# Pacing of the source-row gathers in the edge-filter phase

A Trainium2 kernel in raw Bass, reviewed for correctness before it was run.

## The reference

~~~python
import numpy as np
import jax
import jax.numpy as jnp
def _softmax(x, axis=-1):
    return jax.nn.softmax(x, axis=axis)
def _gelu(x):
    return jax.nn.gelu(x, approximate=True)
def _silu(x):
    return jax.nn.silu(x)
def _sigmoid(x):
    return jax.nn.sigmoid(x)
def _layernorm(x, axis=-1, eps=1e-05):
    m = jnp.mean(x, axis=axis, keepdims=True)
    v = jnp.var(x, axis=axis, keepdims=True)
    return (x - m) / jnp.sqrt(v + eps)
def _scatter_add(tgt, idx, src, axis=0):
    return tgt.at[idx].add(src)
def _segment_sum(src, seg, n):
    return jax.ops.segment_sum(src, seg, n)
kernel_name = 'mk_gnn_resnorm_d2_gnn_r8_9f5202'
def setup_inputs(seed: int=0):
    np.random.seed(seed)
    _w = jnp.asarray
    def _rec_inputs():
        import jax
        import jax.numpy as jnp
        _gk = jax.random.key(seed)
        x = -0.0003713 + 1 * jax.random.normal(jax.random.fold_in(_gk, 1), (6250, 128), jnp.float32)
        src = jax.random.randint(jax.random.fold_in(_gk, 2), (200000,), 0, 6250, jnp.int32)
        dst = jnp.minimum((6250 * jax.random.uniform(jax.random.fold_in(_gk, 3), (200000,)) ** 2.0).astype(jnp.int32), 49999)
        _o = jnp.argsort(dst, stable=True)
        src = src[_o]
        dst = dst[_o]
        edge_attr_128 = jax.random.uniform(jax.random.fold_in(_gk, 12), (200000, 128), jnp.float32, 0.0, 1)
        edge_weight = jax.random.uniform(jax.random.fold_in(_gk, 13), (200000,), jnp.float32, 0.0, 4.99999)
        return (x, src, dst, edge_attr_128, edge_weight)
    x, src, dst, edge_attr_128, edge_weight = _rec_inputs()
    def _L0_gnn_setup():
        import jax, jax.numpy as jnp
        import numpy as np
        N_NODES = 12500
        N_RAND_EDGES = 200000
        D = 128
        def _graph_conv(x, W, b, src, dst, norm_src, norm_dst, n_nodes, act):
            h = x @ W
            m = h[src] * norm_src[:, None]
            agg = jax.ops.segment_sum(m, dst, num_segments=n_nodes)
            out = agg * norm_dst[:, None] + b
            return jax.nn.relu(out) if act else out
        key = jax.random.key(seed)
        k_feat, k_src, k_dst, k_w1, k_w2, k_w3 = jax.random.split(key, 6)
        feats = jax.random.normal(k_feat, (N_NODES, D), dtype=jnp.float32)
        src_r = jax.random.randint(k_src, (N_RAND_EDGES,), 0, N_NODES, dtype=jnp.int64)
        dst_r = jax.random.randint(k_dst, (N_RAND_EDGES,), 0, N_NODES, dtype=jnp.int64)
        loops = jnp.arange(N_NODES, dtype=jnp.int64)
        src = jnp.concatenate([src_r, loops])
        dst = jnp.concatenate([dst_r, loops])
        scale = 1.0 / np.sqrt(D)
        W1 = jax.random.normal(k_w1, (D, D), dtype=jnp.float32) * scale
        W2 = jax.random.normal(k_w2, (D, D), dtype=jnp.float32) * scale
        W3 = jax.random.normal(k_w3, (D, D), dtype=jnp.float32) * scale
        b1 = jnp.zeros((D,), dtype=jnp.float32)
        b2 = jnp.zeros((D,), dtype=jnp.float32)
        b3 = jnp.zeros((D,), dtype=jnp.float32)
        return {'feats': feats, 'W1': W1, 'b1': b1, 'W2': W2, 'b2': b2, 'W3': W3, 'b3': b3, 'src': src, 'dst': dst}
    _L0_gnn_all = _L0_gnn_setup()
    _L0_gnn_in = {k: v for k, v in _L0_gnn_all.items() if k in ('W1', 'b1', 'W2', 'b2', 'W3', 'b3')}
    del _L0_gnn_all
    def _L1_gnn_setup():
        import jax, jax.numpy as jnp
        import numpy as np
        IN_FEATS = 128
        OUT_FEATS = 128
        N_NODES = 2500
        N_EDGES = 80000
        R_MIN, R_MAX = (0.0, 5.0)
        LN2 = 0.6931471805599453
        def ssp(x):
            return jax.nn.softplus(x) - LN2
        key = jax.random.key(seed)
        ks = jax.random.split(key, 12)
        h = jax.random.normal(ks[0], (N_NODES, IN_FEATS), dtype=jnp.float32)
        edge_feat = jax.random.uniform(ks[1], (N_EDGES, IN_FEATS), dtype=jnp.float32)
        dist = jax.random.uniform(ks[2], (N_EDGES,), dtype=jnp.float32) * R_MAX
        src = jax.random.randint(ks[3], (N_EDGES,), 0, N_NODES)
        dst = jax.random.randint(ks[4], (N_EDGES,), 0, N_NODES)
        s = 0.1
        W1 = jax.random.normal(ks[5], (IN_FEATS, IN_FEATS), dtype=jnp.float32) * s
        b1 = jnp.zeros((IN_FEATS,), dtype=jnp.float32)
        W2 = jax.random.normal(ks[6], (IN_FEATS, IN_FEATS), dtype=jnp.float32) * s
        b2 = jnp.zeros((IN_FEATS,), dtype=jnp.float32)
        W3 = jax.random.normal(ks[7], (IN_FEATS, OUT_FEATS), dtype=jnp.float32) * s
        b3 = jnp.zeros((OUT_FEATS,), dtype=jnp.float32)
        return {'h': h, 'edge_feat': edge_feat, 'dist': dist, 'src': src, 'dst': dst, 'W1': W1, 'b1': b1, 'W2': W2, 'b2': b2, 'W3': W3, 'b3': b3}
    _L1_gnn_all = _L1_gnn_setup()
    _L1_gnn_in = {k: v for k, v in _L1_gnn_all.items() if k in ('W1', 'b1', 'W2', 'b2', 'W3', 'b3')}
    del _L1_gnn_all
    return {'x': x, 'src': src, 'dst': dst, 'edge_attr_128': edge_attr_128, 'edge_weight': edge_weight, 'L0_gnn_W1': _L0_gnn_in['W1'], 'L0_gnn_b1': _L0_gnn_in['b1'], 'L0_gnn_W2': _L0_gnn_in['W2'], 'L0_gnn_b2': _L0_gnn_in['b2'], 'L0_gnn_W3': _L0_gnn_in['W3'], 'L0_gnn_b3': _L0_gnn_in['b3'], 'L1_gnn_W1': _L1_gnn_in['W1'], 'L1_gnn_b1': _L1_gnn_in['b1'], 'L1_gnn_W2': _L1_gnn_in['W2'], 'L1_gnn_b2': _L1_gnn_in['b2'], 'L1_gnn_W3': _L1_gnn_in['W3'], 'L1_gnn_b3': _L1_gnn_in['b3']}
def reference(x, src, dst, edge_attr_128, edge_weight, L0_gnn_W1, L0_gnn_b1, L0_gnn_W2, L0_gnn_b2, L0_gnn_W3, L0_gnn_b3, L1_gnn_W1, L1_gnn_b1, L1_gnn_W2, L1_gnn_b2, L1_gnn_W3, L1_gnn_b3):
    import jax
    import jax.numpy as jnp
    def _L0_gnn_ref(feats, W1, b1, W2, b2, W3, b3, src, dst):
        import jax, jax.numpy as jnp
        import numpy as np
        N_NODES = 12500
        N_RAND_EDGES = 200000
        D = 128
        def _graph_conv(x, W, b, src, dst, norm_src, norm_dst, n_nodes, act):
            h = x @ W
            m = h[src] * norm_src[:, None]
            agg = jax.ops.segment_sum(m, dst, num_segments=n_nodes)
            out = agg * norm_dst[:, None] + b
            return jax.nn.relu(out) if act else out
        n = feats.shape[0]
        ones = jnp.ones(src.shape[0], dtype=feats.dtype)
        deg_out = jnp.clip(jax.ops.segment_sum(ones, src, num_segments=n), 1.0)
        deg_in = jnp.clip(jax.ops.segment_sum(ones, dst, num_segments=n), 1.0)
        norm_src = jax.lax.rsqrt(deg_out)[src]
        norm_dst = jax.lax.rsqrt(deg_in)
        h = _graph_conv(feats, W1, b1, src, dst, norm_src, norm_dst, n, act=True)
        h = _graph_conv(h, W2, b2, src, dst, norm_src, norm_dst, n, act=True)
        h = _graph_conv(h, W3, b3, src, dst, norm_src, norm_dst, n, act=False)
        return h
    def _L1_gnn_ref(h, edge_feat, dist, src, dst, W1, b1, W2, b2, W3, b3):
        import jax, jax.numpy as jnp
        import numpy as np
        IN_FEATS = 128
        OUT_FEATS = 128
        N_NODES = 2500
        N_EDGES = 80000
        R_MIN, R_MAX = (0.0, 5.0)
        LN2 = 0.6931471805599453
        def ssp(x):
            return jax.nn.softplus(x) - LN2
        n_nodes = h.shape[0]
        centers = jnp.linspace(R_MIN, R_MAX, IN_FEATS, dtype=jnp.float32)
        delta = (R_MAX - R_MIN) / (IN_FEATS - 1)
        coeff = -0.5 / (delta * delta)
        bf = jnp.exp(coeff * (dist[:, None] - centers[None, :]) ** 2)
        bf = ssp(bf @ W1 + b1)
        bf = ssp(bf @ W2 + b2)
        cut = jnp.where(dist < R_MAX, 0.5 * (jnp.cos(jnp.pi * dist / R_MAX) + 1.0), 0.0)
        msg = h[src] * edge_feat * bf * cut[:, None]
        agg = jax.ops.segment_prod(msg, dst, num_segments=n_nodes)
        out = ssp(agg @ W3 + b3)
        return out
    x = _layernorm(x + _L0_gnn_ref(x, L0_gnn_W1, L0_gnn_b1, L0_gnn_W2, L0_gnn_b2, L0_gnn_W3, L0_gnn_b3, src, dst), axis=-1)
    x = _layernorm(x + _L1_gnn_ref(x, edge_attr_128, edge_weight, src, dst, L1_gnn_W1, L1_gnn_b1, L1_gnn_W2, L1_gnn_b2, L1_gnn_W3, L1_gnn_b3), axis=-1)
    return x
_drawn_inputs = setup_inputs
def setup_inputs(seed=0):
    import zlib
    import numpy as np
    out = dict(_drawn_inputs(seed))
    spreads = {'L0_gnn_b1': (0.0, 0.277),
     'L0_gnn_b2': (0.0, 0.1),
     'L0_gnn_b3': (0.0, 0.1),
     'L1_gnn_b1': (0.0, 0.1),
     'L1_gnn_b2': (0.0, 0.1),
     'L1_gnn_b3': (0.0, 0.1)}
    factors = {'edge_weight': 8.0, 'L0_gnn_W1': 7.991}
    for name, (base, spread) in spreads.items():
        noise = np.random.default_rng([zlib.crc32(name.encode()), seed]).standard_normal(out[name].shape)
        drawn = base * np.exp(spread * noise) if base else spread * noise
        out[name] = jnp.asarray(drawn.astype(out[name].dtype))
    for name, factor in factors.items():
        out[name] = (out[name] * factor).astype(out[name].dtype)
    return out
~~~

## The kernel before

This version failed with a semaphore race:

~~~text
SemaphoreRace: Pool (I-16854) waits for semaphore $172 s_hgat0 >= 16, which can be met by Pool (I-16848) (incremented it to 16) and also by Pool (I-16851) (incremented it to 32): on hardware the wait may pass after either.
~~~

Parts that the change does not touch are left out, as marked.

~~~python
import math
import numpy as np
import concourse.bass as bass
from concourse import mybir
from contextlib import ExitStack
F32 = mybir.dt.float32
BF16 = mybir.dt.bfloat16
F32R = mybir.dt.float32r
I32 = mybir.dt.int32
ALU = mybir.AluOpType
ACT = mybir.ActivationFunctionType
P = 128
N = 6250
E = 200000
D = 128
NT = -(-N // P)
NP = NT * P
CH = -(-E // P)
C4 = 4
BLK = P * C4
STREAMS = 8
SUPER = 4
PBLK = STREAMS * P
TS = SUPER * -(-E // (P * STREAMS * SUPER))
EPP = STREAMS * TS
EP = P * EPP
CT = -(-(EP // P) // P)
GS = 10
IS = 7 * GS
IH = NT * IS
SB = 490
BLOCKS = 16
S = BLOCKS * SB
ITS = S // IS
ST = -(-S // P)
SP_ = ST * P
PARTS = 2
NG7 = 7
RING = 7
WIDE = 2
NEAR = 4
NEARC = NEAR * IS
PADNODE = 8191
SRCBITS = 13
CUTOFF = 5.0
LN2 = 0.6931471805599453
SOFT_MAX = 18.0
EPS = 1e-5
DELTA = CUTOFF / (D - 1)
COEFF = -0.5 / (DELTA * DELTA)
KT = 2 * STREAMS
KW = TS // 2
KL = E - (P - 1) * EPP
SUPERS = TS // SUPER
HGRP = 4
groups = [(a, min(a + HGRP, NT)) for a in range(0, NT, HGRP)]
NG = len(groups)
assert 0 < KL < EPP and KL % SUPER == 0 and KT % 4 == 0 and TS % 2 == 0 and KW <= P
assert CH + N - 1 <= S and BLOCKS * SB == ITS * IS and NT == NG7 * NG7
def gnn(nc, x, src, dst, edge_attr, edge_weight, w1, b1, w2, b2, w3, b3, v1, c1, v2, c2, v3, c3, out):
    scratch = lambda name, shape, dt: nc.dram_tensor(name, shape, dt, kind="Internal").ap()
# ... lines 62 to 69 left out
    ONES_ROW = EP
# ... lines 71 to 73 left out
    with outer:
        sb_in = lambda stack: (lambda name, shape, dt=F32: stack.enter_context(nc.sbuf_tensor(name, shape, dt)))
        sb = sb_in(outer)
        sem = lambda name: outer.enter_context(nc.semaphore(name))
        prep_sems = []
        def psem(name):
            prep_sems.append(nc.alloc_semaphore(name=name))
# ... lines 81 to 99 left out
        psum = outer.enter_context(nc.psum_tensor("psum", [P, 8 * 512], F32))
        banks = [psum[:, 512 * i:512 * i + 512] for i in range(8)]
        x_sb = sb("x_sb", [P, NT, D])
        with ExitStack() as ph:
# ... lines 104 to 126 left out
            RTILES = 9
# ... lines 128 to 159 left out
            RB = [-(-j * 16 * IS // P) for j in range(8)]
# ... lines 161 to 164 left out
            FIRSTS = CT * (2 * P + NT + ST) + 1
# ... lines 166 to 177 left out
            first_hots = []
            for n, at in ((P, 0), (NT, P), (P, P + NT), (ST, 2 * P + NT)):
                first_hots.append(flat[:, CT * at:CT * (at + n)].rearrange("p (c n) -> p c n", n=n))
            TBANKS = 3
            fills = []
# ... lines 183 to 204 left out
            with nc.Block() as block:
# ... lines 206 to 264 left out
                @block.gpsimd
                def _(pool):
                    nc.gpsimd.memset(ones_row[:], 1.0)
                    nc.gpsimd.iota(iota_i, [[1, P]], base=0, channel_multiplier=0)
# ... lines 269 to 272 left out
                    pk_rows = pk_d.rearrange("(c e) -> c e", e=P)
                    pool.wait_ge(s_chunk, 1)
                    pool.wait_ge(s_pks, 16)
                    for j in range(7):
                        if j >= 2:
                            pool.wait_ge(s_hib, j - 1)
                        for t in range(RB[j], RB[j + 1]):
                            pool.indirect_dma_start(out=rows[:, j % 2, t - RB[j], :], out_offset=None, in_=pk_rows,
                                                    in_offset=bass.IndirectOffsetOnAxis(ap=chunk_i[:, t:t + 1], axis=0)
                                                    ).then_inc(s_row[j], 16)
                @block.vector
                def _(dve):
# ... lines 285 to 371 left out
                    def hots(i, u):
                        r, at = u % 2, bass.ds(i * (4 * IS) + u * IS, IS)
                        lo_of = lo_t[:, at].rearrange("p (g s) -> p g s", g=7)
                        nc.vector.tensor_tensor(lo_hot[:, r], lo_of.unsqueeze(2).to_broadcast([P, 7, P, GS]),
                                                rep_lo[:].unsqueeze(1).to_broadcast([P, 7, P, GS]), ALU.is_equal)
                        pairs_of = (NT + 1) // 2
                        nc.vector.tensor_tensor(hi_hot[:, r].rearrange("p s (h a) -> p s h a", a=2),
                                                hi_t[:, at, :].unsqueeze(2).to_broadcast([P, IS, pairs_of, 2]),
                                                rep_hi[:].rearrange("p (h a) -> p h a", a=2).unsqueeze(1).to_broadcast(
                                                    [P, IS, pairs_of, 2]), ALU.is_equal).then_inc(s_hots, 1)
# ... lines 382 to 582 left out
        with ExitStack() as ph:
# ... lines 584 to 622 left out
            LATE = next(t for t in range(NT) if blocks_for(t) == BLOCKS)
            assert NT - 7 < LATE < NT
            PARTS_AT = {7: 0, 8: 1, 10: 2, 12: 3, 14: 4}
            assert all(blocks_for(7 * q + 6) <= b - 1 for b, q in PARTS_AT.items())
            X_AT = {5: 0, 6: 1, 7: 2, 8: 3, 10: 4, 12: 5, 14: 6}
            LEAD = [(0, g) for g in range(5)] + [(1, g) for g in range(5)] + [(0, 5), (0, 6), (1, 5), (1, 6)]
            FIRST_DONE = LEAD.index((0, 6)) + 1
# ... lines 630 to 649 left out
            NORMS = [(7 * q, 7 * q + 7) for q in range(6)] + [(42, LATE), (LATE, NT)]
            CUTS = (0, 35, LATE, NT)
            NORMS_TO = (5, 7, 8)
            STORES = [(7 * q, 7 * q + 7) for q in range(5)] + [(35, LATE), (LATE, NT)]
# ... lines 654 to 658 left out
            with nc.Block() as block:
# ... lines 660 to 707 left out
                @block.gpsimd
                def _(pool):
                    for t in range(NT):
                        pool.indirect_dma_start(out=pairs[:, t, :], out_offset=None, in_=pair_d,
                                                in_offset=bass.IndirectOffsetOnAxis(ap=last_i[:, t:t + 1], axis=0)
                                                ).then_inc(s_pairs, 16)
                    for k in range(1, 4):
                        pool.wait_ge(s_hp, NG7 * k)
                        for t in range(NT):
                            stored = blocks_for(t)
                            if t == 0 or stored != blocks_for(t - 1):
                                for r in range(2):
                                    mine = (BLOCKS * (k - 1) + stored + 1 - r) // 2
                                    pool.wait_ge(s_hst[r], 32 * (mine + 1))
                            pool.indirect_dma_start(out=x_sb[:, t, :], out_offset=None, in_=h_d[0:stored * SB, :],
                                                    in_offset=bass.IndirectOffsetOnAxis(ap=last_i[:, t:t + 1], axis=0)
                                                    ).then_inc(s_xg[t // NG7] if t < LATE else s_xl, 16)
# ... lines 725 to 897 left out
                        dve.wait_ge(s_p1, NG7 * k + q + 1)
                        nc.vector.tensor_tensor(hps[:, 7 * q:7 * q + 7, 1, :], x_sb[:, 7 * q:7 * q + 7, :],
                                                hps_f[:, 7 * q:7 * q + 7, 0, :], ALU.subtract).then_inc(s_hp, 1)
                    def last_rows():
                        dve.wait_ge(s_pairs, 16 * NT)
                        link(nc.vector.tensor_scalar(has_f[:], pairs[:, :, 1], 0.0, None, ALU.is_gt))
                        nc.vector.tensor_scalar(alt_f[:], has_f[:], float(-ONES_ROW), float(ONES_ROW), ALU.mult, ALU.add)
                        link(nc.vector.scalar_tensor_tensor(has_f[:], pairs[:, :, 0], -1.0, has_f[:], ALU.add, ALU.mult))
                        nc.vector.tensor_tensor(last_row[:], has_f[:], alt_f[:], ALU.add)
                    nc.vector.memset(halves[:], 0.5)
                    nc.vector.memset(soft_max[:], SOFT_MAX)
                    nc.vector.tensor_scalar(center[:], pcol[:], -DELTA, None, ALU.mult).then_inc(s_cst, 1)
                    dve.sem_inc(s_scan, 2)
                    def first_bias():
                        dve.wait_ge(s_v, 16 * 4)
                        nc.vector.tensor_scalar(c1_less[:], c1_sb[:], -LN2, None, ALU.add)
                        link(nc.vector.tensor_scalar(c1_turned[:], c1_sb[:], -1.0, SOFT_MAX, ALU.mult, ALU.add))
                    def layer_norm(i):
                        a, b = NORMS[i]
                        q = a // 7
                        dve.wait_ge(s_xr[q % 2], 16 * (q // 2 + 1 + q // 6))
                        gathered(dve, q, 3, b == NT)
                        nc.vector.tensor_tensor(x_sb[:, a:b, :], x_sb[:, a:b, :], x_again[:, q % 2, a - 7 * q:b - 7 * q],
                                                ALU.add).then_inc(s_ln, 1)
                        dve.wait_ge(s_ln, i + 1)
                        if i:
                            dve.wait_ge(s_bn, 2 * i)
                        for t in range(a, b):
                            last = nc.vector.bn_stats(stat[:, t - a, :], x_sb[:, t, :])
                        last.then_inc(s_bn, 1)
                        dve.wait_ge(s_bn, 2 * i + 1)
                        for t in range(a, b):
                            last = nc.vector.bn_aggr(mom[:, t, :], stat[:, t - a, :])
                        last.then_inc(s_bn, 1)
                    def reciprocals(i):
                        a, b = CUTS[i], CUTS[i + 1]
                        dve.wait_ge(s_bn, 2 * NORMS_TO[i])
                        link(nc.vector.tensor_scalar(rstd[:, a:b], mom[:, a:b, 1], EPS, None, ALU.add))
                        nc.vector.reciprocal(rstd[:, a:b], rstd[:, a:b]).then_inc(s_rv, 1)
                    def normalise(i):
                        a, b = STORES[i]
                        dve.wait_ge(s_sd, 1 + (a >= 35) + (a >= LATE))
                        for t in range(a, b):
                            last = nc.vector.tensor_scalar(x_sb[:, t, :], x_sb[:, t, :], mom[:, t, 0:1], rstd[:, t:t + 1],
                                                           ALU.subtract, ALU.mult)
                        last.then_inc(s_x1, 1)
                    scale_h(0, 0)
                    scale_h(0, 1)
                    rest_h(0, 0)
                    widen(0)
                    widen(1)
                    for n in range(3 * BLOCKS):
                        k, b = divmod(n, BLOCKS)
                        if n == 0:
                            clear_carry(0)
                            for q in range(1, NG7):
                                if q + 1 < NG7:
                                    scale_h(0, q + 1)
                                rest_h(0, q)
                                widen(q + 1)
                            first_bias()
                        for g in range(NG7):
                            lead = NG7 * b + g if k and b < 2 else -1
                            if lead in (2, 10):
                                rest_h(k, 5 if b == 0 else 6)
                            if n:
                                widen(NG7 * n + g + 1)
                            if lead == FIRST_DONE:
                                post(At(n - 1), FIRST_DONE)
                            elif g == 0 and n and not (k and b == 1):
                                post(At(n - 1))
                                if b == 0:
                                    clear_carry(k)
                            if n == 1 and g == 1:
                                dve.wait_ge(s_w, 16 * 6)
                            if lead == FIRST_DONE + 1:
                                bias_rows(k, At(n - 1))
                            elif n and g == 1 and not (k and b == 1):
                                bias_rows((n - 1) // BLOCKS, At(n - 1))
                            if lead in (1, 9):
                                scale_h(k, 5 if b == 0 else 6)
                            elif k < 2 and b in PARTS_AT and g == 2:
                                scale_h(k + 1, PARTS_AT[b])
                            elif k < 2 and b == BLOCKS - 1 and 1 <= g <= 5:
                                rest_h(k + 1, g - 1)
                            elif k == 2 and b in PARTS_AT and g == 2:
                                layer_norm(PARTS_AT[b])
                            if n == 4 and g == 3:
                                last_rows()
                            if n == 2 * BLOCKS + 14 and g == 4:
                                dve.wait_ge(s_ln, 5)
                                nc.vector.memset(x_again[:, 0, 6, :], 0.0).then_inc(s_xz, 1)
                            if n == 3 * BLOCKS - 2:
                                if g == 3:
                                    reciprocals(0)
                                elif g >= 5:
                                    normalise(g - 5)
                            if n == 3 * BLOCKS - 1:
                                if 2 <= g <= 4:
                                    normalise(g)
                                elif g == 5:
                                    layer_norm(5)
                    post(At(3 * BLOCKS - 1))
                    bias_rows(2, At(3 * BLOCKS - 1))
                    layer_norm(6)
                    reciprocals(1)
                    normalise(5)
                    layer_norm(7)
                    reciprocals(2)
                    normalise(6)
        with ExitStack() as ph:
            sbt = sb_in(ph)
            U = 4
            Q = 4
            R = 2
            V = 2
            hgat = sbt("hgat", [P, U, STREAMS, D])
            one_b = sbt("one_b", [96, P], BF16)
            c2_b = sbt("c2_b", [96, BLK], BF16)
            c2_hi, c2_mid, c2_lo = (sbt(n, [96, BLK], BF16) for n in ("c2_hi", "c2_mid", "c2_lo"))
            c2_rest = sbt("c2_rest", [96, BLK])
            rows_e = sbt("rows_e", [P, 2, STREAMS, SUPER, D])
            ef = sbt("ef", [P, 2, STREAMS, SUPER, D])
            going = sbt("going", [P, STREAMS, D])
            dist = sbt("dist4", [P, Q, PBLK])
            a1 = sbt("a14", [P, R, PBLK])
            a2 = sbt("a24", [P, V, PBLK])
            by_stream = lambda tile: tile.rearrange("p (s d) -> p s d", d=D)
            fa, fb, fixed = by_stream(a1[:, 0]), by_stream(a2[:, 0]), hgat[:, 0]
            fa_t, fb_t = dist[:, 0], dist[:, 1]
            ct = dist[:, 2:4].rearrange("p q n -> p (q n)")[:, 0:PBLK + 1]
            ps1 = [psum[:, PBLK * r:PBLK * (1 + r)] for r in range(2)]
            ps2 = [psum[:, PBLK * (2 + r):PBLK * (3 + r)] for r in range(2)]
            s_v, s_keep, s_reset, s_run = (sem(n) for n in (
                "s_edge_products", "s_kept_part", "s_reset_part", "s_step_run"))
            s_sq4, s_bas4, s_z14, s_r1, s_e14, s_l14, s_b14 = (sem(n) for n in (
                "s_squared4", "s_basis4", "s_z14", "s_r1", "s_e14", "s_l14", "s_first_softplus"))
            s_z24, s_one, s_r2, s_e24, s_l24, s_g4, s_fin = (sem(n) for n in (
                "s_z24", "s_bias_ready", "s_r2", "s_e24", "s_l24", "s_g4_ready", "s_filter_in_place"))
            s_clear, s_link4 = sem("s_pads_cleared"), sem("s_link4")
            s_di = [sem(f"s_dist4_in{r}") for r in range(Q)]
            s_ei = [sem(f"s_ef4_in{r}") for r in range(2)]
            s_gt = [sem(f"s_hgat{r}") for r in range(U)]
            s_rst = [sem(f"s_run_stored{r}") for r in range(2)]
            s_fab, s_ft, s_ftc, s_ct, s_ctt, s_fg, s_fx, s_fs = (sem(n) for n in (
                "s_factors_ready", "s_factors_turned", "s_factors_copied", "s_carries", "s_carries_turned",
                "s_fix_rows_in", "s_fix_rows_ready", "s_fix_rows_stored"))
            wt_row = wt_d.rearrange("(a b) -> a b", a=1)
            run_rows = run_d[0:EP, :].rearrange("(p s t) d -> p s (t d)", s=STREAMS, t=TS)
            stored_in = lambda r: 16 * len(range(r, SUPERS, 2))
            LASTS = [min(KL - s * TS, TS) // SUPER for s in range(-(-KL // TS))]
            with nc.Block() as block:
                @block.sync
                def _(sp):
                    def store_run(j):
                        sp.wait_ge(s_run, SUPER * (j + 1))
                        sp.dma_start(run_rows[:, :, SUPER * j * D:SUPER * (j + 1) * D],
                                     rows_e[:, j % 2].rearrange("p s t d -> p s (t d)")).then_inc(s_rst[j % 2], 16)
                    def load_dist(f):
                        if f < TS:
                            if f >= Q:
                                sp.wait_ge(s_z14, f - Q + 1)
                            sp.dma_start(dist[:, f % Q], wt_row[:, f * PBLK:(f + 1) * PBLK].to_broadcast([P, PBLK])
                                         ).then_inc(s_di[f % Q], 16)
                    def load_ef(j):
                        if j < SUPERS:
                            if j >= 2:
                                sp.wait_ge(s_fin, SUPER * (j - 1))
                            into = ef[:, j % 2].rearrange("p s t d -> p s (t d)")
                            at = slice(SUPER * j * D, SUPER * (j + 1) * D)
                            for p0, p1 in ((0, 112), (112, P - 1)):
                                sp.dma_start(into[p0:p1], ef_most[p0:p1, :, at]).then_inc(s_ei[j % 2], 16)
                            n = sum(1 for m in LASTS if j < m)
                            of_last = bass.AP(edge_attr.tensor, ((P - 1) * EPP + SUPER * j) * D,
                                              [[EPP * D, 1], [TS * D, n], [1, SUPER * D]])
                            sp.dma_start(into[P - 1:P, 0:n], of_last).then_inc(s_ei[j % 2], 16)
                    for r in range(Q):
                        load_dist(r)
                    sp.wait_ge(s_clear, 1)
                    for j in range(2):
                        load_ef(j)
                    for f in range(TS + 2):
                        load_dist(f + Q)
                        j = f // SUPER - 1
                        if f % SUPER == 2 and 0 <= j < SUPERS - 1:
                            load_ef(j + 2)
                            store_run(j)
                    store_run(SUPERS - 1)
                    for r in range(2):
                        sp.wait_ge(s_rst[r], stored_in(r))
                @block.gpsimd
                def _(pool):
                    for f in range(TS):
                        if f >= U:
                            pool.wait_ge(s_v, f - U + 1)
                        for s in range(STREAMS):
                            at = STREAMS * f + s - 2
                            if at >= 0:
                                pool.wait_ge(s_gt[at // STREAMS % U], 16 * (at // STREAMS // U * STREAMS + at % STREAMS + 1))
                            pool.indirect_dma_start(out=hgat[:, f % U, s, :], out_offset=None, in_=x1_d,
                                                    in_offset=bass.IndirectOffsetOnAxis(ap=edge_src[:, s, f:f + 1], axis=0)
                                                    ).then_inc(s_gt[f % U], 16)
                    pool.wait_ge(s_v, TS)
                    for r in range(2):
                        pool.wait_ge(s_rst[r], stored_in(r))
                    for s in range(STREAMS):
                        pool.indirect_dma_start(out=fixed[:, s, :], out_offset=None, in_=run_d,
                                                in_offset=bass.IndirectOffsetOnAxis(ap=e_row[:, s:s + 1], axis=0)
                                                ).then_inc(s_fg, 16)
                    pool.wait_ge(s_fx, 1)
                    for s in range(STREAMS):
                        pool.indirect_dma_start(out=run_d, out_offset=bass.IndirectOffsetOnAxis(ap=e_row[:, s:s + 1], axis=0),
                                                in_=fixed[:, s, :], in_offset=None).then_inc(s_fs, 16)
                    pool.wait_ge(s_fs, 16 * STREAMS)
                @block.scalar
                def _(act):
                    def square(f):
                        if f < TS:
                            act.wait_ge(s_di[f % Q], 16 * (f // Q + 1))
                            nc.scalar.activation(dist[:, f % Q], dist[:, f % Q], ACT.Square, bias=center[:]
                                                 ).then_inc(s_sq4, 1)
                    def gauss(f):
                        if f < TS:
                            act.wait_ge(s_sq4, f + 1)
                            nc.scalar.activation(dist[:, f % Q], dist[:, f % Q], ACT.Exp, scale=COEFF).then_inc(s_bas4, 1)
                    def rest1(f):
                        if f < TS:
                            act.wait_ge(s_z14, f + 1)
                            if f >= R:
                                act.wait_ge(s_z24, f - R + 1)
                            nc.scalar.activation(a1[:, f % R], ps1[f % 2], ACT.Relu, bias=c1_turned[:], scale=-1.0
                                                 ).then_inc(s_r1, 1)
                    def exp1(f):
                        if f < TS:
                            act.wait_ge(s_r1, f + 1)
                            nc.scalar.activation(a1[:, f % R], a1[:, f % R], ACT.Exp, bias=soft_max[:], scale=-1.0
                                                 ).then_inc(s_e14, 1)
                    def log1(f):
                        if f < TS:
                            act.wait_ge(s_e14, f + 1)
                            nc.scalar.activation(a1[:, f % R], a1[:, f % R], ACT.Ln, bias=halves[:], scale=0.5
                                                 ).then_inc(s_l14, 1)
                    def rest2(f):
                        if f >= 0:
                            act.wait_ge(s_z24, f + 1)
                            if f >= V:
                                act.wait_ge(s_g4, f - V + 1)
                            nc.scalar.activation(a2[:, f % V], ps2[f % 2], ACT.Relu, bias=soft_max[:], scale=-1.0
                                                 ).then_inc(s_r2, 1)
                    def exp2(f):
                        if f >= 0:
                            act.wait_ge(s_r2, f + 1)
                            nc.scalar.activation(a2[:, f % V], a2[:, f % V], ACT.Exp, bias=soft_max[:], scale=-1.0
                                                 ).then_inc(s_e24, 1)
                    def log2(f):
                        if f >= 0:
                            act.wait_ge(s_e24, f + 1)
                            nc.scalar.activation(a2[:, f % V], a2[:, f % V], ACT.Ln, bias=halves[:], scale=0.5
                                                 ).then_inc(s_l24, 1)
                    nc.scalar.preload_act_table_set("natural_log_exp_and_others")
                    for f in range(2):
                        square(f)
                        gauss(f)
                    for n in range(TS + 1):
                        rest1(n)
                        square(n + 2)
                        exp1(n)
                        rest2(n - 1)
                        log1(n)
                        exp2(n - 1)
                        gauss(n + 2)
                        log2(n - 1)
                @block.tensor
                def _(pe):
                    def z1(f):
                        pe.wait_ge(s_bas4, f.value(1, 1))
                        if f.reg is not None or f.const >= 2:
                            pe.wait_ge(s_b14, f.value(1, -1))
                        for a in range(0, PBLK, BLK):
                            last = nc.tensor.matmul(ps1[f.parity()][:, a:a + BLK], v1_sb[:], dist[:, f.ring(Q), a:a + BLK],
                                                    start=True, stop=True)
                        last.then_inc(s_z14, 1)
                    def z2(f):
                        z = ps2[f.parity()]
                        if f.reg is not None or f.const >= 2:
                            pe.wait_ge(s_run, f.value(1, -1))
                        for a in range(0, PBLK, BLK):
                            nc.tensor.matmul(z[:, a:a + BLK], one_b[:], c2_b[:], start=True, stop=False)
                            if a == 0:
                                pe.wait_ge(s_b14, f.value(1, 1))
                            for c in range(C4):
                                at = a + c * P
                                last = nc.tensor.matmul(z[:, at:at + D], a1[:, f.parity(), at:at + P], v2_sb[:],
                                                        start=False, stop=c == C4 - 1)
                        last.then_inc(s_z24, 1)
                    TURNS = (TS - 1 - Q) // Q
                    z1(At(0))
                    pe.wait_ge(s_one, 1)
                    for n in range(Q):
                        z1(At(n + 1))
                        z2(At(n))
                    with pe.Fori(0, TURNS) as it:
                        for h in range(Q):
                            z1(At(Q + h + 1, it, Q))
                            z2(At(Q + h, it, Q))
                    for n in range(Q * (TURNS + 1), TS):
                        if n + 1 < TS:
                            z1(At(n + 1))
                        z2(At(n))
                    pe.wait_ge(s_fab, 2)
                    for f_, of in ((fa, ps1[0]), (fb, ps1[1])):
                        for s in range(STREAMS):
                            last = nc.tensor.transpose(of[:, s * P:(s + 1) * P], f_[:, s, :], ident[:])
                    last.then_inc(s_ft, 1)
                    pe.wait_ge(s_ct, 2)
                    carry_of = ct[:, 0:PBLK].rearrange("d (p s) -> d s p", s=STREAMS)
                    for s in range(STREAMS):
                        last = nc.tensor.transpose(ps2[0][:, s * D:(s + 1) * D], carry_of[:, s, :], ident[:])
                    last.then_inc(s_ctt, 1)
                @block.vector
                def _(dve):
                    links = [0]
                    def link(ins):
                        links[0] += 1
                        ins.then_inc(s_link4, 1)
                        dve.wait_ge(s_link4, links[0])
                    rows_of = lambda f: rows_e[:, f // SUPER % 2, :, f % SUPER, :]
                    all_of = lambda tile, f: tile[:, :, f:f + 1].to_broadcast([P, STREAMS, D])
                    def first_softplus(f):
                        dve.wait_ge(s_l14, f + 1)
                        nc.vector.scalar_tensor_tensor(a1[:, f % R], ps1[f % 2], c1_less[:, 0:1], a1[:, f % R], ALU.add,
                                                       ALU.max).then_inc(s_b14, 1)
                    def larger(f):
                        z = ps2[f % 2]
                        dve.wait_ge(s_l24, f + 1)
                        nc.vector.scalar_tensor_tensor(z, z, -LN2, a2[:, f % V], ALU.add, ALU.max).then_inc(s_g4, 1)
                    def times_ef(f):
                        z, j = by_stream(ps2[f % 2]), f // SUPER
                        dve.wait_ge(s_g4, f + 1)
                        dve.wait_ge(s_ei[j % 2], 48 * (j // 2 + 1))
                        nc.vector.tensor_tensor(z, z, ef[:, j % 2, :, f % SUPER, :], ALU.mult).then_inc(s_fin, 1)
                    def products(f):
                        z = by_stream(ps2[f % 2])
                        dve.wait_ge(s_fin, f + 1)
                        dve.wait_ge(s_gt[f % U], 16 * STREAMS * (f // U + 1))
                        nc.vector.tensor_tensor(z, hgat[:, f % U], z, ALU.mult).then_inc(s_v, 1)
                    def keep(f):
                        if f:
                            dve.wait_ge(s_run, f)
                        nc.vector.tensor_tensor(going[:], rows_of(f - 1 if f else 2 * SUPER - 1), all_of(edge_same, f),
                                                ALU.mult).then_inc(s_keep, 1)
                    def reset(f):
                        dve.wait_ge(s_keep, f + 1)
                        nc.vector.tensor_tensor(going[:], going[:], all_of(edge_first, f), ALU.add).then_inc(s_reset, 1)
                    def run_on(f):
                        j = f // SUPER
                        dve.wait_ge(s_v, f + 1)
                        dve.wait_ge(s_reset, f + 1)
                        if j >= 2 and f % SUPER == 0:
                            dve.wait_ge(s_rst[j % 2], 16 * (j // 2))
                        nc.vector.tensor_tensor(rows_of(f), going[:], by_stream(ps2[f % 2]), ALU.mult).then_inc(s_run, 1)
                    nc.vector.memset(ef[96:P].rearrange("p r s t d -> p (r s t d)"), 1.0).then_inc(s_clear, 1)
                    nc.vector.memset(one_b[:], 1.0)
                    nc.vector.memset(c2_b[:], 0.0)
                    nc.vector.memset(rows_of(2 * SUPER - 1), 0.0)
                    link(nc.vector.tensor_copy(c2_hi[:], c2_all[0:96, :]))
                    link(nc.vector.tensor_tensor(c2_rest[:], c2_all[0:96, :], c2_hi[:], ALU.subtract))
                    link(nc.vector.tensor_copy(c2_mid[:], c2_rest[:]))
                    link(nc.vector.tensor_tensor(c2_rest[:], c2_rest[:], c2_mid[:], ALU.subtract))
                    link(nc.vector.tensor_copy(c2_lo[:], c2_rest[:]))
                    for p, part in ((0, c2_hi), (32, c2_mid), (64, c2_lo)):
                        last = nc.vector.tensor_copy(c2_b[p:p + 1, :], part[p:p + 1, :])
                    last.then_inc(s_one, 1)
                    first_softplus(0)
                    keep(0)
                    for f in range(TS):
                        if f + 1 < TS:
                            first_softplus(f + 1)
                        reset(f)
                        larger(f)
                        times_ef(f)
                        products(f)
                        run_on(f)
                        if f + 1 < TS:
                            keep(f + 1)
                    last = rows_of(TS - 1)
                    of_part = lambda tile: tile[:].unsqueeze(2).to_broadcast([P, STREAMS, D])
                    dve.wait_ge(s_run, TS)
                    nc.vector.tensor_tensor(fa, last, of_part(part_same), ALU.mult).then_inc(s_fab, 1)
                    link(nc.vector.tensor_tensor(fb, last, of_part(part_new), ALU.mult))
                    nc.vector.tensor_tensor(fb, fb, of_part(part_one), ALU.add).then_inc(s_fab, 1)
                    nc.vector.memset(ct[:, 0:1], 1.0).then_inc(s_ct, 1)
                    dve.wait_ge(s_ft, 1)
                    in_order = lambda tile: tile.rearrange("d (p s) -> d s p", s=STREAMS)
# ... lines 1292 to 1298 left out
        with ExitStack() as ph:
# ... lines 1300 to 1307 left out
            ZB = 4
# ... lines 1309 to 1318 left out
            with nc.Block() as block:
# ... lines 1320 to 1332 left out
                @block.gpsimd
                def _(pool):
                    for g, (a, b) in enumerate(groups):
                        for t in range(a, b):
                            pool.indirect_dma_start(out=prod[:, t, :], out_offset=None, in_=run_d,
                                                    in_offset=bass.IndirectOffsetOnAxis(ap=last_row[:, t:t + 1], axis=0)
                                                    ).then_inc(s_pg[g], 16)
# ... lines 1340 to 1435 left out
_INS = ["x", "src", "dst", "edge_attr_128", "edge_weight",
        "L0_gnn_W1", "L0_gnn_b1", "L0_gnn_W2", "L0_gnn_b2", "L0_gnn_W3", "L0_gnn_b3",
        "L1_gnn_W1", "L1_gnn_b1", "L1_gnn_W2", "L1_gnn_b2", "L1_gnn_W3", "L1_gnn_b3"]
def kernel(**inputs):
# ... lines 1440 to 1443 left out
    for name in _INS:
        a = np.ascontiguousarray(inputs[name])
        arrays[f"in_{name}"] = a
        args.append(nc.dram_tensor(f"in_{name}", a.shape, mybir.dt.from_np(a.dtype), kind="ExternalInput").ap())
    res = nc.dram_tensor("out_x", (N, D), F32, kind="ExternalOutput").ap()
# ... lines 1449 to 1452 left out
~~~

## The change

The edge phase gathers eight 128-row blocks of `x1_d` per step into a four-slot ring, `hgat`, issued from the Pool queue. Previously each gather waited for the gather two places before it, on the gathers' own semaphores. Now Pool issues all eight gathers of a step together. It is paced once per step by the vector engine's release of the slot (`s_v`) and by the tensor engine's progress through the second filter product (`s_z24`).

~~~diff
--- before.py
+++ after.py
@@ -1089,12 +1089,10 @@
                 def _(pool):
                     for f in range(TS):
                         if f >= U:
                             pool.wait_ge(s_v, f - U + 1)
+                            pool.wait_ge(s_z24, f - 2)
                         for s in range(STREAMS):
-                            at = STREAMS * f + s - 2
-                            if at >= 0:
-                                pool.wait_ge(s_gt[at // STREAMS % U], 16 * (at // STREAMS // U * STREAMS + at % STREAMS + 1))
                             pool.indirect_dma_start(out=hgat[:, f % U, s, :], out_offset=None, in_=x1_d,
                                                     in_offset=bass.IndirectOffsetOnAxis(ap=edge_src[:, s, f:f + 1], axis=0)
                                                     ).then_inc(s_gt[f % U], 16)
                     pool.wait_ge(s_v, TS)
~~~

## The check

The check is the build for the chip, then a run in the instruction-level simulator with its race detector on. The run must end, and the outputs must be finite and agree with the reference within bounds. The ways it can end:

A. it passes
B. a data race: two accesses to the same memory (SBUF, PSUM or DRAM) that nothing orders, a PSUM bank conflict among them
C. a semaphore race: a wait that different increments can meet, or an increment or clear that is not ordered with a wait and can change what the wait sees
D. deadlock or hang: instructions wait on each other for ever, whether the build finds the cycle, the simulator stops, or the run times out
E. NaN or inf turns up in an output or on the way
F. wrong values: finite, but they differ from the reference by more than the check allows
G. a read of memory that was never written or still holds another tile's data, or an access out of bounds
H. the build refuses the kernel: no space, an operand or instruction that the hardware rules do not allow, or a check of the builder such as low-precision accumulation
I. the chip stops the program with an error

## The review, before the run

**Semaphore of the old failure, `s_gt[r]`.** The partial waits on it (16, 32, ...) are gone from Pool. The only wait left is in `products`: `dve.wait_ge(s_gt[f % U], 16 * STREAMS * (f // U + 1))`.
- Each step adds 8 × 16 = 128 to its slot's semaphore, so the wait asks for the whole of every step issued on that slot. All eight transfers must have landed, whatever their order. The Trainium skill's "DMA: Bandwidth & Descriptors" says that only the full count means that the data has landed.
- The next increments of that semaphore come from step f+4. Pool issues it after `pool.wait_ge(s_v, f - U + 1)`, which for step f+4 is `s_v >= f+1`. `products(f)` makes that increment after its own `s_gt` wait, so no later gather can fill in the count. The last value is 49 × 128 = 6272.

**The ring `hgat`.** Gather f overwrites slot f % 4, last read by `products(f-4)`, which raises `s_v` to f-3, the value awaited. The write-after-write against gather f-4 is ordered through `s_gt`, DVE and `s_v`. The removed waits were not needed for this.

**The new wait, `pool.wait_ge(s_z24, f - 2)`.** `z2(g)` raises `s_z24` to g+1, so this asks for `z2(f-3)`. Only PE increments it, by one, in program order, so no two unordered increments can meet the wait. The values run from 2 (f=4) to 193 (f=195).
- PE makes 196 increments: TS = 196 and TURNS = 47. That is 4 in the prologue, 188 in the loop and 4 in the tail.

**Deadlock, the least trusted place.** What does `z2(f-3)` need?
- It needs `s_run >= f-4`, that is `run_on(f-5)`, hence gathers up to f-5.
- It needs `s_b14 >= f-2`, that is `first_softplus(f-3)`. DVE issues this at the head of trip f-4, before `products(f-4)`.
- `z1(f-2)` stands before it on PE. It needs `first_softplus(f-4)` and `gauss(f-2)`. ACT issues `gauss(f-2)` in trip n = f-4, after `rest2(f-5)`, which needs `z2(f-5)` and `larger(f-7)`.
- `load_dist(f-2)` needs only `z1(f-6)`.

Nothing in that chain needs gather f or later. At f = 4, `z2(1)` needs `first_softplus(1)`, `z1(2)` and `gauss(2)`, none of which needs a gather beyond step 0. There is no cycle.

SP cannot close one either. `store_run(j)` is reached at f = 4j+6, after `z1(4j+6)`, which depends on `first_softplus(4j+4)` in DVE trip 4j+3. The store is first needed by `run_on(4j+8)`.

**Outstanding gathers.** The first four steps now put up to 32 gathers in flight. The previous phase issues 49 back to back for `pairs`, so the depth is not new. At about nine descriptors per engine and side each, 32 gathers come to about 288. By the same skill page's ring layout, a 16 KiB carveout over 16 partitions has room for about 1024 per engine.

**Checked and found safe.**
- `ps1`: `z1(f)` waits for `first_softplus(f-2)`, which follows `rest1(f-2)`.
- `ps2`: `z2(f)` waits for `run_on(f-2)`. The two halves lie in separate banks.
- `a1`: `rest1(f)` waits for `z2(f-2)`. `a2`: `rest2(f)` waits for `larger(f-2)`.
- `ef`: three loads per half match the 48 per wait, since n in `of_last` is 4 or 5. Reuse waits on `s_fin`.
- `rows_e`: `run_on` at the start of block j waits for store j-2.
- `fixed`, which is `hgat[:, 0]`: its gathers come after `pool.wait_ge(s_v, TS)` and after both run-store counts, 400 and 384.
- Shapes, indices, dtypes and arithmetic are unchanged.

**What remains open.** The earlier run stopped at the third gather. The rest of this phase and the last phase are therefore not shown to be clean by that run, and some of their lines are not visible. The visible parts hold.

Chances: A 83%, B 4%, C 4%, D 3%, E 1%, F 3%, G 1%, H 0.5%, I 0.5%.

Forecast: A

## The result

The version passed the check. It also gave the right result on a Trainium2 chip.

## Why

**What the earlier run decides.** The earlier version stopped on `s_hgat0 >= 16`. The removed line asks `16 * (at // STREAMS // U * STREAMS + at % STREAMS + 1)` of `s_gt[at // STREAMS % U]`. On slot 0 that equals 16 only for at = 0, which is f = 0, s = 2.

By then Pool had issued two gathers, s = 0 and s = 1, and both add 16 to `s_gt[0]`. Nothing orders their completions, so either could be the one that brings the count to 16. The message says so: "on hardware the wait may pass after either". The change removes this whole family of waits.

**The remaining wait on `s_gt`.** It is `dve.wait_ge(s_gt[f % U], 16 * STREAMS * (f // U + 1))`. A step adds 8 × 16 = 128 to its slot, so step 0 asks for 128, step 4 for 256, and so on up to 6272. This is every increment issued on that slot so far, so the order in which the eight land does not matter.

That holds only because step f+4 cannot add to the same semaphore early. Pool issues it after `pool.wait_ge(s_v, f - U + 1)`, which for step f+4 asks for f+1. That increment comes from `products(f)`, which stands after its own `s_gt` wait on DVE. The Trainium skill's "DMA: Bandwidth & Descriptors" describes the hazard that this avoids: with two DMAs in flight on one semaphore, the later one can fill in the count of the earlier.

**The slot itself.** Gather f overwrites slot f % 4, which `products(f-4)` reads. The same `s_v` wait, for f-3, orders the two. The gathers of step f-4 are ordered before those of step f through `s_gt`, DVE and `s_v`.

A wait one lower, `f - U`, would let gather f start while `products(f-4)` still reads or waits (not run). The `s_z24` wait would not repair that: `z2(f-3)` implies `run_on(f-5)` and `first_softplus(f-3)`, but not `products(f-4)`.

**The added wait, `pool.wait_ge(s_z24, f - 2)`.** Only PE increments `s_z24`, once per `z2`, in order, so each value has one maker. Over the loop Pool asks for 2 up to 193, and PE makes 196.

In Pool's code the wait stands before gather f. The awaited `z2(f-3)` waits for `s_run >= f-4`, so it needs gathers up to f-5, issued earlier in Pool's code. Before it on PE stands `z1(f-2)`, which needs `first_softplus(f-4)` and `gauss(f-2)`. These rest on steps no later than f-5 as far as gathers go. On SP, the `load_dist` for f-2 can stand behind a `store_run`, but only one that needs runs already older than that. No chain comes back to gather f.

A target that is too large would break it. With `f + 2` in place of `f - 2`, the last trip, f = 195, would ask for 197 of 196 and never pass (not run).

**Not settled.** The `s_z24` wait orders no access to `hgat` that `s_v` leaves open. A version with the old waits removed and without this one is not shown, so whether it is needed for the check, or only sets the pace, is open. How many of the first 32 gathers are truly in flight together is not shown either.

## On a chip

Nothing shown here says that a simulator pass settles whether the descriptor space of the Pool queue holds up to 32 gathers issued without a wait; the Trainium skill's "Debugging Trainium Hangs" lists too many descriptors for that space as a cause of hangs. Here the run on the chip gave the right result, which answers this for the timing of that run and, by itself, for no other.

## The review in hindsight

The forecast was right. The step that decided it was the count on `s_gt`: "Each step adds 8 × 16 = 128 to its slot's semaphore, so the wait asks for the whole of every step issued on that slot", joined to the remark that step f+4 is issued only after `products(f)` has raised `s_v`. The other needed step was tracing `z2(f-3)` back to gathers no later than f-5.

One flaw is real. The review put the ring's room at "about 1024 per engine" and rested it on the page with the ring layout. That page gives the 16 partitions; the 16 KiB size is stated elsewhere in the skill, and an even share per engine is stated nowhere. The figure was an estimate and should have been marked so.

The review also showed that the `s_z24` wait is harmless without saying that it orders nothing on `hgat` beyond what `s_v` does.

## What to carry to other kernels

When several DMAs in flight share one semaphore, a wait for part of the total can be met by the wrong one; wait for the full total of the batch, counted on top of all earlier batches on that semaphore. Then check that the next batch on that semaphore is issued only once the counted one is known to have landed, for instance, as here, after the consumer has passed its wait. When a wait is added to pace a queue, trace what the awaited step needs back to that same queue, and compare the largest value asked for on the last trip with the number of increments made.
